# A change to a kernel

A Trainium2 kernel in raw Bass. Each change is traced through the code before it is run; then its result is given, and at the end why.

## The inputs

From the reference program:

~~~python
kernel_name = 'mk_lm_tower_d1_tok_ids2048_r4_fe0bb3'
~~~

The reference program's inputs, by name, type and shape:

~~~text
x: int32 [2, 1024]
L0_tok_hot_token_ids: int32 [8000]
L0_tok_hot_emb_w: float32 [8000, 512]
L0_tok_cold_emb_w: float32 [24000, 128]
L0_tok_proj_w: float32 [512, 128]
L0_attn_w_project: float32 [1536, 512]
L0_attn_w_out: float32 [512, 512]
L0_ffn_Wr: float32 [16, 512]
L0_ffn_bias: float32 [16]
L0_ffn_Wg: float32 [16, 512, 256]
L0_ffn_Wu: float32 [16, 512, 256]
L0_ffn_Wd: float32 [16, 256, 512]
L0_ffn_sWg: float32 [512, 256]
L0_ffn_sWu: float32 [512, 256]
L0_ffn_sWd: float32 [256, 512]
~~~

## The kernel

This version passes the check below. Parts that the changes do not touch are left out, as marked.

~~~python
from contextlib import ExitStack
import concourse.bass as bass
from concourse import mybir
F32 = mybir.dt.float32
F32R = mybir.dt.float32r
BF16 = mybir.dt.bfloat16
I32 = mybir.dt.int32
U32 = mybir.dt.uint32
ALU = mybir.AluOpType
ACT = mybir.ActivationFunctionType
AX = mybir.AxisListType
P = 128
VOCAB, NUM_HOT, NUM_COLD = 32000, 8000, 24000
BATCH, SEQ, D = 2, 1024, 512
T = BATCH * SEQ
NT = T // P
KC = D // P
LATENT = 128
HEADS, HD = 16, 32
GROUPS, GH = HEADS // 4, 4
ATT_SCALE = float(HD) ** -0.5
QT = SEQ // P
LN_EPS = 1e-5
E, TOPK, FF = 16, 2, 256
W_EPS = 1e-9
HI = VOCAB // 256
HOT_P, HOT_C = 125, 64
# ... lines 28 to 41 stand in the diff
    def __call__(self, ins):
        ins.then_inc(self.sem, 1)
        self.n = self.n + 1
        self.eng.wait_ge(self.sem, self.n)
def build(nc, a, out):
    ctx = ExitStack()
    with ctx:
        def sb(name, shape, dt=F32, where=ctx):
            return where.enter_context(nc.sbuf_tensor(name, shape, dt))
        def sem(name):
            return ctx.enter_context(nc.semaphore(name))
        ident = sb("ident", [P, P])
# ... lines 54 to 65 left out
        psum = ctx.enter_context(nc.psum_tensor("psum", [P, 8, 512], F32))
        def bank(i, n=1):
            return psum[:, i:i + n, :].rearrange("p a n -> p (a n)")
        xn2_dram = nc.dram_tensor("xn2_scratch", [T, D], F32, kind="Internal").ap()
        h_dram = nc.dram_tensor("h_scratch", [T, D], F32, kind="Internal").ap()
        xnT = sb("xnT", [P, KC, T])
        tok_ctx = ExitStack()
        tk = lambda name, shape, dt=F32: sb(name, shape, dt, tok_ctx)
        oh_hi = tk("oh_hi", [HOT_P, HOT_C, HI], BF16)
# ... lines 75 to 81 stand in the diff
        hot_lo = tk("hot_lo", [HOT_P, HOT_C])
# ... lines 83 to 94 stand in the diff
        tab_a = tk("tab_a", [HI, 512], BF16)
        tab_b = tk("tab_b", [HI, 256], BF16)
        tab_c = tk("tab_c", [HI, 1], BF16)
        tok_oh = tk("tok_oh", [P, NT, HI], BF16)
        tok_ohT = tk("tok_ohT", [HI, NT, P], BF16)
        prod = tk("prod", [P, 2, 2, 256])
        below = tk("below", [P, NT])
# ... lines 102 to 119 stand in the diff
        ak = lambda name, shape, dt=F32: sb(name, shape, dt, att_ctx)
        w_unit = ak("w_unit", [P, KC, 3 * P])
        full = ak("full", [P, 2, 512])
        part_hi = ak("part_hi", [P, 2, SEQ], F32R)
        part_lo = ak("part_lo", [P, 2, SEQ], F32R)
        q_stack, k_stack, v_unit = [], [], []
        for b in range(BATCH):
            v_unit.append(ak(f"v_unit{b}", [P, QT, P]))
# ... lines 128 to 135 left out
        z_rows = ak("z_rows", [P, 2, P])
# ... lines 137 to 242 left out
        s_wl = [sem(f"expert_loaded{i}") for i in range(WRING)]
        s_wr = sem("expert_weights_ready")
# ... lines 245 to 251 stand in the diff
        s_hi = sem("high_parts_ready")
        s_lo = sem("low_parts_ready")
        s_stack = [sem(f"stacks_loaded{b}") for b in range(BATCH)]
        s_S = sem("scores_ready")
# ... lines 256 to 264 left out
        s_AT = sem("attnT_ready")
# ... lines 266 to 278 left out
        s_zero = sem("gather_buffers_zeroed")
# ... lines 280 to 286 left out
        s_looked = sem("lookup_reduced")
        s_rows = sem("row_numbers_ready")
        s_hotg = [sem(f"hot_gathered{i}") for i in range(NT)]
        s_coldg = [sem(f"cold_gathered{i}") for i in range(NT)]
        s_coldT = sem("cold_turned")
        s_coldC = sem("cold_copied")
        s_cvec = sem("cold_projected")
        s_h = sem("h_ready")
        s_hst = sem("h_stored")
        s_var = sem("variance_ready")
        s_rstd = sem("rstd_ready")
        s_xn = sem("xn_ready")
        s_xT = sem("xn_turned")
        s_xC = sem("xnT_ready")
        block = ctx.enter_context(nc.Block())
        BATCHES = 4
        PER = NT // BATCHES
        HEAD = 16
# ... lines 305 to 310 stand in the diff
            return "dve" if k else "act"
        banks = [(i, h, k) for i in range(QT) for h in range(GH) for k in range(turned_banks(i))]
        UB = len(banks)
        UCOPY = {e: sum(copier(*x) == e for x in banks) for e in ("act", "dve")}
        def bank_no(i, h, k):
            return banks.index((i, h, k))
        def copies(e, upto):
            return sum(copier(*x) == e for x in banks[:upto])
        def wait_bank_free(pe, u, n):
            m = n - 2
            x = banks[m % UB]
# ... lines 322 to 399 stand in the diff
                t0 = b * SEQ + half * 512
                mm = pe.matmul(bank(7), w_unit[:, k, side * P:(side + 1) * P], xnT[:, k, t0:t0 + 512],
                               start=(k == 0), stop=(k == KC - 1), skip_group_check=True)
            else:
                t0 = b * SEQ + ((f - 4) * 4 + k) * P
                for c in range(KC):
                    mm = pe.matmul(bank(7)[:, k * P:(k + 1) * P], xnT[:, c, t0:t0 + P],
# ... lines 407 to 416 stand in the diff
                    c1 = min(max((i + 1) * P, c0 + 256), c0 + 512)
                    own = c0 <= i * P < c1
                    mm = pe.matmul(dst[:, c0:c1], qs, k_stack[b][:, h, c0:c1], start=True, stop=not own)
                    if own:
                        mm = pe.matmul(dst[:, i * P:(i + 1) * P], ident_bf[:, :], mask_bf[:, :], start=False,
                                       stop=True)
                mm.then_inc(s_S, 1)
            def turn(u, n):
                i, h = n // GH, n % GH
                pe.wait_ge(s_E, HEAD + u * STEPS + n + 1)
                for k in range(turned_banks(i)):
                    m = bank_no(i, h, k)
                    wait_bank_free(pe, u, m)
                    for j in range(4 * k, min(4 * k + 4, i + 1)):
# ... lines 431 to 437 stand in the diff
                pe.wait_ge(s_AT, HEAD + u * QT + i)
                for j in range(i + 1):
                    for h in range(GH):
                        pe.matmul(bank(6)[32 * h:32 * h + 32, 0:P], v_unit[b][:, j, 32 * h:32 * h + 32],
                                  probsT[i % 2][:, h, j * P:(j + 1) * P], start=(j == 0), stop=(j == i))
# ... lines 443 to 479 stand in the diff
                if copier(i, h, k) != who:
                    continue
                m = bank_no(i, h, k)
                eng.wait_ge(s_T, HEAD + u * UB + m + 1)
                eng.wait_ge(s_PV, HEAD + u * QT + i - 1)
                c0, c1 = 4 * k * P, min(4 * k + 4, i + 1) * P
                dst, src = probsT[i % 2][:, h, c0:c1], bank(4 + m % 2)[:, 0:c1 - c0]
                if who == "act":
                    eng.copy(dst, src).then_inc(s_Ca, 1)
                else:
                    eng.tensor_copy(dst, src).then_inc(s_Cd, 1)
        def att_act(act):
            def exp(u, n):
                i, h = n // GH, n % GH
                act.wait_ge(s_M, HEAD + u * STEPS + n + 1)
# ... lines 495 to 499 left out
                act.wait_ge(s_Z, HEAD + u * QT + i - 1)
# ... lines 501 to 503 left out
            def z_row(u, i):
# ... lines 505 to 534 stand in the diff
                dve.wait_ge(s_E, HEAD + u * STEPS + n - 3)
                dve.tensor_reduce(nmax[:, n % 4:n % 4 + 1], bank(2 * (n % 2), 2)[:, 0:(i + 1) * P], AX.X,
                                  ALU.min).then_inc(s_M, 1)
            def z_invert(u, i):
                dve.wait_ge(s_E, HEAD + u * STEPS + GH * i + GH)
                dve.wait_ge(s_PV, HEAD + u * QT + i - 1)
                dve.reciprocal(z_rec[:, i % 2, :], z_sum[:, i % 2, :]).then_inc(s_Zr, 1)
# ... lines 542 to 580 stand in the diff
                pool.wait_ge(s_xn, c - 1)
            pool.tensor_tensor(rstd[:, c % 2:c % 2 + 1], mv[:, c % 2, 1:2], half_neg[:, :],
                               ALU.pow).then_inc(s_rstd, 1)
        ATT_DONE = HEAD + 2 * GROUPS * QT
# ... lines 585 to 589 left out
        def moe_sp(sp):
            units = 2 * GROUPS
            sp.wait_ge(s_hst, 16 * NT)
            sp.wait_ge(s_fill, HEAD + FILLS * units)
            sp.wait_ge(s_stack[1], STACKED * GROUPS)
            sp.wait_ge(s_fact, HEAD + FILLS // 2 * units)
            sp.wait_ge(s_fdve, HEAD + FILLS // 2 * units)
            sp.wait_ge(s_S, HEAD + STEPS * (units - 1))
            sp.wait_ge(s_PV, HEAD + QT * (units - 1))
            sp.dma_start(wo[:, :, :], a["woT"]).then_inc(s_wo, 16)
            for c in range(NT):
                if c == NT - KC:
                    sp.wait_ge(s_wolo, KC)
                sp.dma_start(acc[:, c, :], h_dram[c * P:(c + 1) * P, :]).then_inc(s_hl[c], 16)
            sp.dma_start(wr[:, :, :], a["wrT"]).then_inc(s_rtw, 16)
            sp.dma_start(bias[:, :], a["bias"]).then_inc(s_rtw, 16)
            sp.wait_ge(s_AT, ATT_DONE)
# ... lines 607 to 630 left out
            sp.dma_start(out[T:T + P, :], acc[:, 0, :]).then_inc(s_pad, 16)
# ... lines 632 to 640 left out
        def moe_pool(pool):
# ... lines 642 to 647 left out
            def split_weights(c):
                w = (KC + 2) * D // NT
                part = lambda x: x.rearrange("p k n -> p (k n)")[:, c * w:(c + 1) * w]
                if c == 0:
                    pool.wait_ge(s_sw, 32)
                pool.tensor_copy(part(ws_hi[:, :, :]), part(ws_full[:, 0:KC + 2, :])).then_inc(s_wshi, 1)
                pool.wait_ge(s_wshi, c + 1)
                pool.tensor_tensor(part(ws_lo[:, :, :]), part(ws_full[:, 0:KC + 2, :]),
                                   part(ws_hi[:, :, :]).bitcast(F32), ALU.subtract).then_inc(s_wslo, 1)
            def split_rows(c):
# ... lines 658 to 664 left out
                pool.tensor_copy(hi, src).then_inc(s_xshi, 1)
                pool.wait_ge(s_xshi, c + 1)
                pool.tensor_tensor(lo, src, hi.bitcast(F32), ALU.subtract).then_inc(s_xslo, 1)
# ... lines 668 to 963 left out
        def moe_pe(pe):
# ... lines 965 to 1013 left out
            def ranks():
# ... lines 1015 to 1025 left out
                mm.then_inc(s_rank, 1)
# ... lines 1027 to 1032 left out
            def gate_up(n, p, k0, k1, lhs, rhs):
# ... lines 1034 to 1038 left out
                if k1 == KC:
                    mm.then_inc(s_gu, 1)
            def turn_gated(n, p):
# ... lines 1042 to 1046 left out
                mm.then_inc(s_gT, 1)
            def shared_down(n):
# ... lines 1049 to 1052 left out
                for k in range(2):
                    for t, (g, w) in enumerate(((gs_hi, ws_hi), (gs_lo, ws_hi), (gs_hi, ws_lo))):
                        mm = pe.matmul(bank(6 + p), g[:, p, k * P:(k + 1) * P], w[:, KC + k, :],
                                       start=(k == 0 and t == 0), stop=(k == 1 and t == 2))
                mm.then_inc(s_y, 1)
# ... lines 1058 to 1068 left out
            def turn_rows(m, s, first):
# ... lines 1070 to 1072 left out
                for k in range(KC):
                    mm = pe.transpose(bank(s)[:, k * P:(k + 1) * P], x_rows[s][:, k * P:(k + 1) * P], ident[:, :])
                mm.then_inc(s_xT2, 1)
            def routed(m, s, before, after):
                n = SHARED + 2 * m + s
                e = pe.value_load(tile_e_i[0:1, bass.ds(2 * m + s, 1)], min_val=0, max_val=E - 1)
                half = pe.snap(e % WRING)
# ... lines 1080 to 1096 left out
            def down_of(n, p, j, half):
# ... lines 1098 to 1102 left out
                for k in range(2):
                    mm = pe.matmul(bank(6 + p), gated_T[:, p, k * P:(k + 1) * P],
                                   w_dn[:, bass.ds(half, 1), k, :].rearrange("p o n -> p (o n)"), start=(k == 0),
                                   stop=(k == 1))
                mm.then_inc(s_y, 1)
# ... lines 1108 to 1120 left out
        def _(sp):
            sp.dma_start(hot_ids[:, :], a["hot_ids"]).then_inc(s_in, 16)
# ... lines 1123 to 1142 stand in the diff
        def _(pool):
            for s in (s_lo, s_hi):
                pool.sem_inc(s, HEAD)
            pool.memset(xn[:, 0, :], 0.0).then_inc(s_zeros, 1)
            for m, v in ((ident, 0.0), (ident_bf, 0.0), (tri_bf, 1.0), (mask_bf, 0.0)):
# ... lines 1148 to 1166 left out
            for m in (ident, ident_bf):
                pool.affine_select(out=m[:, :], in_=m[:, :], compare_op=ALU.not_equal, fill=1.0, base=0,
                                   pattern=[[-1, P]], channel_multiplier=1).then_inc(s_const, 1)
            pool.affine_select(out=tri_bf[:, :], in_=tri_bf[:, :], compare_op=ALU.is_gt, fill=0.0, base=0,
# ... lines 1171 to 1194 stand in the diff
        def _(act):
            for s in (s_E, s_Ca, s_fact, s_ZR):
# ... lines 1197 to 1204 left out
                                   scale=chunk1[:, c:c + 1]).then_inc(s_chunk_act, 1)
            for k in range(2):
# ... lines 1207 to 1225 stand in the diff
        def _(dve):
            for s in (s_M, s_Cd, s_Zr, s_Z, s_AT, s_fdve):
# ... lines 1228 to 1243 left out
            for c in range(HOT_C):
# ... lines 1245 to 1248 left out
                if c % 2 == 0:
                    dve.tensor_scalar(oh_lo[:, c, 1, :], iota_bf[0:HOT_P, :], hot_lo[:, c:c + 1],
                                      chunk1[:, c:c + 1], ALU.is_equal, ALU.mult).then_inc(s_chunk, 1)
# ... lines 1252 to 1271 left out
            dve.tensor_copy(tab_a[:, 0:256], seen[:, :]).then_inc(s_tab, 1)
            def look_up(c):
                s = c % 2
                if c >= 2:
                    dve.wait_ge(s_looked, 2 * (c - 1))
                dve.wait_ge(s_look, c + 1)
                for part, test, total in ((0, ALU.is_le, below), (1, ALU.is_equal, hot_no)):
                    dve.scalar_tensor_tensor(out=prod[:, s, part, :], in0=iota_bf[:, :], scalar=tok_lo[:, c:c + 1],
                                             in1=bank(4 + s)[:, 256 * part:256 * part + 256], op0=test,
                                             op1=ALU.mult, accum_out=total[:, c:c + 1]).then_inc(s_looked, 1)
            def row_numbers(k):
                r = slice(k * PER, (k + 1) * PER)
                dve.wait_ge(s_looked, 2 * (k + 1) * PER)
                step(dve.tensor_scalar(tmp_a[:, r], hot_no[:, r], 0.0, SKIP, ALU.is_equal, ALU.mult))
                step(dve.tensor_tensor(tmp_a[:, r], tmp_a[:, r], hot_no[:, r], ALU.add))
                dve.tensor_scalar(hot_row[:, r], tmp_a[:, r], -1.0, None, ALU.add).then_inc(s_dve, 1)
                step.n += 1
                step(dve.tensor_tensor(tmp_b[:, r], tok_f[:, r], below[:, r], ALU.subtract))
                step(dve.tensor_scalar(tmp_b[:, r], tmp_b[:, r], 0.0, float(NUM_COLD - 1), ALU.max, ALU.min))
                step(dve.tensor_scalar(tmp_a[:, r], hot_no[:, r], 0.0, SKIP, ALU.is_gt, ALU.mult))
                dve.tensor_tensor(cold_row[:, r], tmp_a[:, r], tmp_b[:, r], ALU.add).then_inc(s_rows, 1)
            def embed(c):
                s = c % 2
# ... lines 1295 to 1303 stand in the diff
                s = c % 2
# ... lines 1305 to 1324 stand in the diff
            for s in (s_S, s_T, s_fill, s_PV):
                pe.sem_inc(s, HEAD)
            pe.wait_ge(s_const, 9)
            for c in range(HOT_C):
# ... lines 1329 to 1331 left out
                pe.matmul(bank(0)[0:HI, :], oh_hi[:, c, :], oh_lo[:, c, :, :].rearrange("p a n -> p (a n)"),
                          start=(c == 0), stop=False, skip_group_check=True)
                mm = pe.matmul(bank(0)[0:HI, 256:512], oh_hi_row[:, c, :], oh_lo[:, c, 0, :],
                               start=False, stop=(c == HOT_C - 1), skip_group_check=True)
            mm.then_inc(s_table, 1)
            for k in range(2):
                pe.wait_ge(s_toh, 8 * k + 8)
                for c in range(8):
                    mm = pe.transpose(bank(2 + k).bitcast(BF16)[0:HI, c * P:(c + 1) * P], tok_oh[:, 8 * k + c, :],
                                      ident_bf[:, :])
                mm.then_inc(s_tohT, 1)
            pe.wait_ge(s_seen, 1)
            pe.matmul(bank(1)[0:HI, 0:1], tri_bf[0:HI, 0:HI], seen_b[:, :], start=True,
# ... lines 1345 to 1351 stand in the diff
                oh = tok_ohT[:, c, :]
                pe.matmul(b, oh, tab_a[:, :], start=True, stop=False, skip_group_check=True)
# ... lines 1354 to 1390 stand in the diff
    import numpy as np
    c = np.ascontiguousarray
    def gate_up(wg, wu):
        return c(np.concatenate([wg, wu], -1).reshape(-1, KC, P, D).transpose(0, 2, 1, 3))
    def down(wd):
        return c(wd.reshape(-1, FF // P, P, D).transpose(0, 2, 1, 3))
    return {
        "tok_ids": c(f["x"].reshape(NT, P).T),
# ... lines 1399 to 1425 left out
~~~

## The check

Each version is built for the chip and then run in the instruction-level simulator with its race detector on. The run must end, and the outputs must be finite and agree with the reference within bounds. A version can fail by a data race, a semaphore race, a deadlock, NaN or inf, wrong values, a read of memory that it has not written, or a refusal by the build. The simulator fills memory that was never written with NaN and refuses most reads of bytes that still belong to an earlier tile.

## Change 1, to the kernel above

~~~diff
--- before.py
+++ after.py
@@ -28,14 +28,16 @@
 SKIP = 100000.0
 TILES = TOPK * T // P + E - 1
 WRING = 4
-LAG = 4
+EARLY = 3
 SPLIT0 = 5
 SLOT_RING = 6
 SLOT0 = 6
-FILL0 = NT // BATCH + 3
+HALF = NT // BATCH
+FILL0 = HALF - 1
+FILL_ORDER = (0, 2, 4, 1, 3, 5)
+TOKEN_STEPS = (0, 1, 2, 4, 5, 6, 8, 9, 10, 12, 13, 14)
 PSLOTS = 2
 GATHER_AHEAD = 4
-ZERO_PARTS = 4
 class Chain:
     def __init__(self, eng, sem, start=0):
         self.eng, self.sem, self.n = eng, sem, start
@@ -75,7 +77,6 @@
         oh_hi_row = tk("oh_hi_row", [HOT_P, HOT_C, HI], BF16)
         oh_lo = tk("oh_lo", [HOT_P, HOT_C, 2, 256], BF16)
         hot_ids = tk("hot_ids", [HOT_P, HOT_C], I32)
-        tok_ids = tk("tok_ids", [P, NT], I32)
         hot_f = tk("hot_f", [HOT_P, HOT_C])
         hot_wrap = tk("hot_wrap", [HOT_P, HOT_C])
         hot_hi = tk("hot_hi", [HOT_P, HOT_C])
@@ -83,12 +84,23 @@
         hot_i = tk("hot_i", [HOT_P, 2, HOT_C], I32)
         row64 = tk("row64", [HOT_P, 1])
         chunk1 = tk("chunk1", [HOT_P, HOT_C])
+        seen = tk("seen", [HI, 256])
+        hot_row = tk("hot_row", [P, NT], I32)
+        cold_row = tk("cold_row", [P, NT], I32)
+        projT = tk("projT", [LATENT, D])
+        hot_b1 = tk("hot_b1", [P, HALF, D])
+        cold_b1 = tk("cold_b1", [P, HALF, LATENT])
+        cold_T = tk("cold_T", [P, 2, P])
+        stats = tk("stats", [P, 2, 6])
+        mv = tk("mv", [P, 2, 2])
+        rstd = tk("rstd", [P, 2])
+        xn = tk("xn", [P, 2, D])
+        tok_ids = tk("tok_ids", [P, NT], I32)
         tok_f = tk("tok_f", [P, NT])
         tok_wrap = tk("tok_wrap", [P, NT])
         tok_i = tk("tok_i", [P, 3, NT], I32)
         tok_hi = tk("tok_hi", [P, NT])
         tok_lo = tk("tok_lo", [P, NT])
-        seen = tk("seen", [HI, 256])
         seen_n = tk("seen_n", [HI, 1])
         seen_b = tk("seen_b", [HI, 1], BF16)
         rank_i = tk("rank_i", [HI, 3, 256], I32)
@@ -102,18 +114,10 @@
         hot_no = tk("hot_no", [P, NT])
         tmp_a = tk("tmp_a", [P, NT])
         tmp_b = tk("tmp_b", [P, NT])
-        hot_row = tk("hot_row", [P, NT], I32)
-        cold_row = tk("cold_row", [P, NT], I32)
-        projT = tk("projT", [LATENT, D])
-        hot_all = tk("hot_all", [P, NT, D])
-        cold_all = tk("cold_all", [P, NT, LATENT])
-        hot_vec = [hot_all[:, i, :] for i in range(NT)]
-        cold_lat = [cold_all[:, i, :] for i in range(NT)]
-        cold_T = tk("cold_T", [P, 2, P])
-        stats = tk("stats", [P, 2, 6])
-        mv = tk("mv", [P, 2, 2])
-        rstd = tk("rstd", [P, 2])
-        xn = tk("xn", [P, 2, D])
+        hot_b0 = tk("hot_b0", [P, HALF, D])
+        cold_b0 = tk("cold_b0", [P, HALF, LATENT])
+        hot_vec = [(hot_b0, hot_b1)[i // HALF][:, i % HALF, :] for i in range(NT)]
+        cold_lat = [(cold_b0, cold_b1)[i // HALF][:, i % HALF, :] for i in range(NT)]
         tok_ctx.close()
         attnT = sb("attnT", [P, GROUPS * T])
         att_ctx = ExitStack()
@@ -245,7 +249,9 @@
         s_yadd = sem("y_added")
         s_pad = sem("spare_rows_stored")
         s_out = sem("out_stored")
-        s_w = sem("unit_weights_loaded")
+        s_w = sem("unit_qk_weights_loaded")
+        s_wv = sem("unit_v_weights_loaded")
+        s_late = sem("second_half_stacks_loaded")
         s_fill = sem("projection_ready")
         s_fact = sem("projection_copied_by_act")
         s_fdve = sem("projection_copied_by_dve")
@@ -305,6 +311,11 @@
         STACKED = 16 * 8 * GH
         STEPS = QT * GH
         FILLS = 6
+        UNITS = BATCH * GROUPS
+        def group_of(u):
+            return u % GROUPS
+        def batch_of(u):
+            return u // GROUPS
         def turned_banks(i):
             return 1 if i < 4 else 2
         def copier(i, h, k):
@@ -322,78 +333,84 @@
             v = u if m >= 0 else u - 1
             e = copier(*x)
             pe.wait_ge(s_Ca if e == "act" else s_Cd, HEAD + v * UCOPY[e] + copies(e, m % UB + 1))
-        def load_w(sp, g):
-            sp.dma_start(w_unit[:, :, :], a["wqkv"][g] if isinstance(g, int) else
-                         a["wqkv"][bass.ds(g, 1), :, :, :].rearrange("o p k n -> (o p) k n")).then_inc(s_w, 16)
-        def stack(sp, u, b, sides=(0, 1), first=False):
-            if not first:
-                sp.wait_ge(s_S, HEAD + (u - 1) * STEPS)
-            for side in sides:
-                st = (q_stack, k_stack)[side][b]
-                sp.wait_ge(s_lo, HEAD + 4 * u + 2 * side + 2)
-                for r in range(4):
-                    low = r % 2 if side == 0 else r // 2
-                    src = part_lo if low else part_hi
-                    for h in range(GH):
-                        sp.dma_start(st[32 * r:32 * r + 32, h, :].bitcast(F32),
-                                     src[32 * h:32 * h + 32, side, :].bitcast(F32)).then_inc(s_stack[b], 16)
+        def load_qk(sp, u):
+            if u >= 1:
+                sp.wait_ge(s_fill, HEAD + FILLS * (u - 1) + FILL_ORDER.index(3) + 1)
+            sp.dma_start(w_unit[:, :, 0:2 * P], a["wqkv"][group_of(u)][:, :, 0:2 * P]).then_inc(s_w, 16)
+        def load_v(sp, u):
+            if u >= 1:
+                sp.wait_ge(s_fill, HEAD + FILLS * u)
+            sp.dma_start(w_unit[:, :, 2 * P:3 * P], a["wqkv"][group_of(u)][:, :, 2 * P:3 * P]).then_inc(s_wv, 16)
+        def stack_side(sp, u, side, c0, c1, landed):
+            st = (q_stack, k_stack)[side][u % 2]
+            for r in range(4):
+                low = r % 2 if side == 0 else r // 2
+                src = part_lo if low else part_hi
+                for h in range(GH):
+                    sp.dma_start(st[32 * r:32 * r + 32, h, c0:c1].bitcast(F32),
+                                 src[32 * h:32 * h + 32, side, c0:c1].bitcast(F32)).then_inc(landed, 16)
+        def first_stack(sp):
+            for half, landed in enumerate((s_stack[0], s_late)):
+                for side in range(2):
+                    sp.wait_ge(s_lo, HEAD + 2 * half + side + 1)
+                    stack_side(sp, 0, side, half * 512, half * 512 + 512, landed)
+        def stack(sp, u, side):
+            sp.wait_ge(s_S, HEAD + (u - 1) * STEPS)
+            sp.wait_ge(s_lo, HEAD + 4 * u + 2 + side + 1)
+            stack_side(sp, u, side, 0, SEQ, s_stack[u % 2])
         def att_sp(sp):
-            def group(g, last):
-                stack(sp, 2 * g + 1, 1)
-                if not last:
-                    sp.wait_ge(s_fill, HEAD + 2 * FILLS * (g + 1))
-                    load_w(sp, g + 1)
-                    stack(sp, 2 * g + 2, 0)
-            with sp.Fori(0, GROUPS - 1) as g:
-                group(g, False)
-            group(GROUPS - 1, True)
+            for u in range(1, UNITS):
+                stack(sp, u, 0)
+                if u + 1 < UNITS:
+                    load_qk(sp, u + 1)
+                stack(sp, u, 1)
+                if u + 1 < UNITS:
+                    load_v(sp, u + 1)
         def passed(pool):
             pool.sem_inc(s_passed, 1)
-        def split_part(pool, u, b, side, half, loaded):
+        def split_part(pool, u, side, half):
             c = slice(half * 512, half * 512 + 512)
-            pool.wait_ge(s_fact if side == 0 else s_fdve, HEAD + 3 * u + half + 1)
-            if loaded is not None:
-                pool.wait_ge(s_stack[1 - b], loaded)
+            part = 2 * half + side
+            pool.wait_ge((s_fact, s_fdve)[side], HEAD + 3 * u + ((1, 1), (3, 2))[half][side])
+            if u == 1 and part == 0:
+                pool.wait_ge(s_late, STACKED)
+            if u >= 1 and part == 0:
+                pool.wait_ge(s_stack[(u - 1) % 2], STACKED * ((u - 1) // 2 + 1))
             passed(pool)
             pool.tensor_copy(part_hi[:, side, c], full[:, side, :]).then_inc(s_hi, 1)
-            pool.wait_ge(s_hi, HEAD + 4 * u + 2 * side + half + 1)
+            pool.wait_ge(s_hi, HEAD + 4 * u + part + 1)
             pool.tensor_tensor(part_lo[:, side, c], full[:, side, :],
                                part_hi[:, side, c].bitcast(F32), ALU.subtract).then_inc(s_lo, 1)
         def att_pool(pool):
-            def split(u, b, loaded):
-                for side in range(2):
-                    for half in range(2):
-                        split_part(pool, u, b, side, half, loaded)
-            def group(g, last):
-                split(2 * g + 1, 1, STACKED * (g + 1))
-                if not last:
-                    split(2 * g + 2, 0, STACKED * (g + 1))
-            with pool.Fori(0, GROUPS - 1) as g:
-                group(g, False)
-            group(GROUPS - 1, True)
-        def fill_evac(eng, who, u, f, b):
+            for u in range(2, UNITS):
+                for half in range(2):
+                    for side in range(2):
+                        split_part(pool, u, side, half)
+        def fill_evac(eng, who, u, o):
+            f = FILL_ORDER[o]
             src = bank(7)
-            n = HEAD + FILLS * u + f + 1
+            n = HEAD + FILLS * u + o + 1
             if f in (0, 1) and who == "act":
                 eng.wait_ge(s_fill, n)
-                eng.wait_ge(s_lo, HEAD + 4 * u + (f if f else -2))
+                eng.wait_ge(s_lo, HEAD + 4 * u + (1 if f else -1))
                 eng.activation(full[:, 0, :], src, ACT.Copy, scale=-ATT_SCALE).then_inc(s_fact, 1)
             if f in (2, 3) and who == "dve":
                 eng.wait_ge(s_fill, n)
-                eng.wait_ge(s_lo, HEAD + 4 * u + (3 if f == 3 else 0))
+                eng.wait_ge(s_lo, HEAD + 4 * u + (2 if f == 3 else 0))
                 eng.tensor_copy(full[:, 1, :], src).then_inc(s_fdve, 1)
             if f in (4, 5) and who == ("act", "dve")[f - 4]:
                 eng.wait_ge(s_fill, n)
                 eng.wait_ge(s_PV, HEAD + (u - 1) * QT)
-                dst = v_unit[b][:, 4 * (f - 4):4 * (f - 4) + 4, :].rearrange("p a n -> p (a n)")
+                dst = v_unit[u % 2][:, 4 * (f - 4):4 * (f - 4) + 4, :].rearrange("p a n -> p (a n)")
                 if who == "act":
                     eng.copy(dst, src).then_inc(s_fact, 1)
                 else:
                     eng.tensor_copy(dst, src).then_inc(s_fdve, 1)
-        def fill_piece(pe, u, b, f, k, loads):
+        def fill_piece(pe, u, o, k):
+            f, b = FILL_ORDER[o], batch_of(u)
             if k == 0:
-                pe.wait_ge(s_w, loads)
-                copied, count = ((s_fdve, 0), (s_fact, 1), (s_fact, 2), (s_fdve, 1), (s_fdve, 2), (s_fact, 3))[f]
+                pe.wait_ge(s_w if f < 4 else s_wv, 16 * (u + 1))
+                copied, count = ((s_fdve, 0), (s_fact, 1), (s_fdve, 1), (s_fact, 2), (s_fact, 3), (s_fdve, 2))[o]
                 pe.wait_ge(copied, HEAD + 3 * u + count)
             if f < 4:
                 side, half = f // 2, f % 2
@@ -407,10 +424,40 @@
                                    w_unit[:, c, 2 * P:3 * P], start=(c == 0), stop=(c == KC - 1))
             if k == KC - 1:
                 mm.then_inc(s_fill, 1)
+        def fill_at(n):
+            o, k = (n - 2) // 5, (n - 2) % 5
+            return (o, k) if n >= 2 and o < FILLS else (None, None)
+        def token_slot(n):
+            return HALF + TOKEN_STEPS.index(n) if n in TOKEN_STEPS else None
+        def cold_turn(pe, c, bank_cols):
+            pe.wait_ge(s_coldg[c], 16)
+            if c >= 2:
+                pe.wait_ge(s_coldC, c - 1)
+            pe.transpose(bank_cols, cold_lat[c], ident[:, :]).then_inc(s_coldT, 1)
+        def cold_project(pe, t, dst):
+            pe.wait_ge(s_coldC, t + 1)
+            pe.matmul(dst, cold_T[:, t % 2, :], projT[:, :], start=True, stop=True).then_inc(s_cvec, 1)
+        def turn_norm(pe, t, dst):
+            pe.wait_ge(s_xn, t + 1)
+            for k in range(KC):
+                mm = pe.transpose(dst[:, k * P:(k + 1) * P], xn[:, t % 2, k * P:(k + 1) * P], ident[:, :])
+            mm.then_inc(s_xT, 1)
+        def cold_bank(c):
+            return bank(6)[:, (2 + c % 2) * P:(3 + c % 2) * P]
+        def norm_bank(t):
+            return bank(2 + t % 2) if t < HALF else bank(3)
+        def vec_bank(t):
+            return bank(t % 2) if t < HALF else bank(1)
         def att_pe(pe):
-            def scores(u, b, n):
+            def scores(u, n):
                 i, h = n // GH, n % GH
+                b = u % 2
                 pe.wait_ge(s_E, HEAD + u * STEPS + n - 1)
+                if u == 0 and n == STEPS // 2:
+                    pe.wait_ge(s_late, STACKED)
+                    pe.wait_ge(s_h, NT)
+                if u == 0 and n == STEPS // 2 + 1:
+                    pe.wait_ge(s_xC, NT)
                 dst = bank(2 * (n % 2), 2)
                 qs = q_stack[b][:, h, i * P:(i + 1) * P]
                 for c0 in range(0, (i + 1) * P, 512):
@@ -431,7 +478,8 @@
                         mm = pe.transpose(bank(4 + m % 2)[:, (j - 4 * k) * P:(j - 4 * k + 1) * P],
                                           probs[n % PSLOTS][:, j * P:(j + 1) * P], ident[:, :])
                     mm.then_inc(s_T, 1)
-            def heads(u, b, i):
+            def heads(u, i):
+                b = u % 2
                 last = bank_no(i, GH - 1, turned_banks(i) - 1) + 1
                 for e, s in (("act", s_Ca), ("dve", s_Cd)):
                     pe.wait_ge(s, HEAD + u * UCOPY[e] + copies(e, last))
@@ -443,37 +491,50 @@
                 pe.wait_ge(s_Z, HEAD + u * QT + i + 1)
                 pe.transpose(bank(6)[:, P:2 * P], z_inv[:, i % 2, :, :].rearrange("p h d -> p (h d)"),
                              ident[:, :]).then_inc(s_PV, 1)
-            def unit(u, b, g, prev, nxt):
+            def token_step(c):
+                if c < NT:
+                    cold_turn(pe, c, cold_bank(c))
+                if HALF <= c - 1 < NT:
+                    t = c - 1
+                    if t >= HALF + 1:
+                        pe.wait_ge(s_h, t)
+                    cold_project(pe, t, vec_bank(t))
+                if HALF <= c - 4 < NT:
+                    t = c - 4
+                    if t >= HALF + 1:
+                        pe.wait_ge(s_xC, t)
+                    turn_norm(pe, t, norm_bank(t))
+            def unit(u):
+                prev, nxt = u > 0, u + 1 < UNITS
                 for n in range(STEPS):
                     if n + 1 < STEPS:
-                        scores(u, b, n + 1)
+                        scores(u, n + 1)
                     elif nxt:
-                        first_scores(u + 1, 1 - b, g + b)
+                        first_scores(u + 1)
                     if n >= 1:
                         turn(u, n - 1)
                     elif prev:
                         turn(u - 1, STEPS - 1)
-                    if nxt and 0 <= (n - 2) // 5 < FILLS and (n - 2) % 5 < KC:
-                        fill_piece(pe, u + 1, 1 - b, (n - 2) // 5, (n - 2) % 5, 16 * (g + 1 + b))
+                    o, k = fill_at(n)
+                    if nxt and o is not None and k < KC:
+                        fill_piece(pe, u + 1, o, k)
                     if n % GH == 2:
                         if n > GH:
-                            heads(u, b, n // GH - 1)
+                            heads(u, n // GH - 1)
                         elif prev:
-                            heads(u - 1, 1 - b, QT - 1)
-            def first_scores(u, b, g):
-                pe.wait_ge(s_stack[b], STACKED * (g + 1))
+                            heads(u - 1, QT - 1)
+                    if u == 0 and token_slot(n) is not None:
+                        token_step(token_slot(n))
+            def first_scores(u):
+                pe.wait_ge(s_stack[u % 2], STACKED * (u // 2 + 1))
                 pe.wait_ge(s_fact, HEAD + 3 * u + 3)
                 pe.wait_ge(s_fdve, HEAD + 3 * u + 3)
-                scores(u, b, 0)
-            first_scores(0, 0, 0)
-            unit(0, 0, 0, False, True)
-            with pe.Fori(0, GROUPS - 1) as g:
-                unit(2 * g + 1, 1, g, True, True)
-                unit(2 * g + 2, 0, g + 1, True, True)
-            last = 2 * GROUPS - 1
-            unit(last, 1, GROUPS - 1, True, False)
-            turn(last, STEPS - 1)
-            heads(last, 1, QT - 1)
+                scores(u, 0)
+            first_scores(0)
+            for u in range(UNITS):
+                unit(u)
+            turn(UNITS - 1, STEPS - 1)
+            heads(UNITS - 1, QT - 1)
         def copy_turned(eng, who, u, n):
             i, h = n // GH, n % GH
             for k in range(turned_banks(i)):
@@ -505,30 +566,39 @@
                 act.wait_ge(s_PV, HEAD + u * QT + i + 1)
                 act.wait_ge(s_AT, HEAD + u * QT + i - 1)
                 act.copy(z_rows[:, i % 2, :], bank(6)[:, P:2 * P]).then_inc(s_ZR, 1)
-            def unit(u, b, prev, nxt):
+            def token_step(c):
+                if c < NT:
+                    cold_copy(act, c)
+                if HALF <= c - 4 < NT:
+                    norm_copy(act, c - 4)
+            def unit(u):
+                prev, nxt = u > 0, u + 1 < UNITS
                 for n in range(STEPS):
+                    if u == 0 and n >= 1 and token_slot(n - 1) is not None:
+                        token_step(token_slot(n - 1))
                     if n >= 2:
                         copy_turned(act, "act", u, n - 2)
                     elif prev:
                         copy_turned(act, "act", u - 1, STEPS + n - 2)
                     exp(u, n)
-                    if nxt and (n - 2) % 5 == 4 % 5 and 0 <= (n - 2) // 5 - 0 < FILLS:
-                        fill_evac(act, "act", u + 1, (n - 2) // 5 - 0, 1 - b)
+                    o, k = fill_at(n)
+                    if nxt and o is not None and k == KC:
+                        fill_evac(act, "act", u + 1, o)
                     if n % GH == 3:
                         if n > GH:
                             z_row(u, n // GH - 1)
                         elif prev:
                             z_row(u - 1, QT - 1)
-            unit(0, 0, False, True)
-            with act.Fori(0, GROUPS - 1) as g:
-                unit(2 * g + 1, 1, True, True)
-                unit(2 * g + 2, 0, True, True)
-            last = 2 * GROUPS - 1
-            unit(last, 1, True, False)
+            act.wait_ge(s_hst, 16 * HALF)
+            act.wait_ge(s_looked, 2 * NT)
+            act.wait_ge(s_rows, BATCHES)
+            for u in range(UNITS):
+                unit(u)
+            last = UNITS - 1
             for n in (STEPS - 2, STEPS - 1):
                 copy_turned(act, "act", last, n)
             z_row(last, QT - 1)
-        def att_dve(dve):
+        def att_dve(dve, token_step):
             def row_max(u, n):
                 i = n // GH
                 dve.wait_ge(s_S, HEAD + u * STEPS + n + 1)
@@ -542,39 +612,51 @@
                 dve.wait_ge(s_Zr, HEAD + u * QT + i + 1)
                 dve.tensor_copy(z_inv[:, i % 2, :, :],
                                 z_rec[:, i % 2, :].unsqueeze(2).to_broadcast([P, GH, HD])).then_inc(s_Z, 1)
-            def normalize(u, b, i, g):
+            def normalize(u, i):
                 dve.wait_ge(s_ZR, HEAD + u * QT + i + 1)
-                dst = attnT[:, bass.ds(g * T + (b * SEQ + i * P), P)]
-                dve.tensor_tensor(dst, bank(6)[:, 0:P], z_rows[:, i % 2, :], ALU.mult).then_inc(s_AT, 1)
-            def unit(u, b, g, pg, nxt):
+                c = group_of(u) * T + batch_of(u) * SEQ + i * P
+                dve.tensor_tensor(attnT[:, c:c + P], bank(6)[:, 0:P], z_rows[:, i % 2, :],
+                                  ALU.mult).then_inc(s_AT, 1)
+            def unit(u):
+                prev, nxt = u > 0, u + 1 < UNITS
                 for n in range(STEPS):
                     row_max(u, n)
-                    if nxt and (n - 2) % 5 == 4 % 5 and 0 <= (n - 2) // 5 - 0 < FILLS:
-                        fill_evac(dve, "dve", u + 1, (n - 2) // 5 - 0, 1 - b)
+                    o, k = fill_at(n)
+                    if nxt and o is not None and k == KC:
+                        fill_evac(dve, "dve", u + 1, o)
                     if n >= 2:
                         copy_turned(dve, "dve", u, n - 2)
-                    elif pg is not None:
+                    elif prev:
                         copy_turned(dve, "dve", u - 1, STEPS + n - 2)
                     if n % GH == 0:
                         if n:
                             z_invert(u, n // GH - 1)
-                        elif pg is not None:
+                        elif prev:
                             z_invert(u - 1, QT - 1)
                     if n % GH == 3:
                         if n > GH:
-                            normalize(u, b, n // GH - 1, g)
-                        elif pg is not None:
-                            normalize(u - 1, 1 - b, QT - 1, pg)
-            unit(0, 0, 0, None, True)
-            with dve.Fori(0, GROUPS - 1) as g:
-                unit(2 * g + 1, 1, g, g, True)
-                unit(2 * g + 2, 0, g + 1, g, True)
-            last = 2 * GROUPS - 1
-            unit(last, 1, GROUPS - 1, GROUPS - 1, False)
+                            normalize(u, n // GH - 1)
+                        elif prev:
+                            normalize(u - 1, QT - 1)
+                    if u == 0 and token_slot(n) is not None:
+                        token_step(token_slot(n))
+            dve.wait_ge(s_hst, 16 * HALF)
+            for u in range(UNITS):
+                unit(u)
+            last = UNITS - 1
             for n in (STEPS - 2, STEPS - 1):
                 copy_turned(dve, "dve", last, n)
             z_invert(last, QT - 1)
-            normalize(last, 1, QT - 1, GROUPS - 1)
+            normalize(last, QT - 1)
+        def cold_copy(act, c):
+            act.wait_ge(s_coldT, c + 1)
+            if c >= 2:
+                act.wait_ge(s_cvec, c - 1)
+            act.copy(cold_T[:, c % 2, :], cold_bank(c)).then_inc(s_coldC, 1)
+        def norm_copy(act, t):
+            act.wait_ge(s_xT, t + 1)
+            act.copy(xnT[:, :, t * P:(t + 1) * P],
+                     norm_bank(t).rearrange("p (k n) -> p k n", k=KC)).then_inc(s_xC, 1)
         def inv_std(pool, c):
             pool.wait_ge(s_var, c + 1)
             if c >= 2:
@@ -1123,20 +1205,27 @@
             sp.dma_start(tok_ids[:, :], a["tok_ids"]).then_inc(s_in, 16)
             sp.dma_start(projT[:, :], a["projT"]).then_inc(s_proj, 16)
             sp.wait_ge(s_zeros, 1)
-            per = NT // ZERO_PARTS
-            for k in range(ZERO_PARTS):
-                sp.dma_start(hot_all[:, k * per:(k + 1) * per, :],
-                             xn[:, 0, :].unsqueeze(1).to_broadcast([P, per, D])).then_inc(s_zero, 16)
-            sp.dma_start(cold_all[:, :, :],
-                         xn[:, 0, 0:LATENT].unsqueeze(1).to_broadcast([P, NT, LATENT])).then_inc(s_zero, 16)
+            for part in (hot_b0, hot_b1):
+                sp.dma_start(part[:, :, :],
+                             xn[:, 0, :].unsqueeze(1).to_broadcast([P, HALF, D])).then_inc(s_zero, 16)
+            for part in (cold_b0, cold_b1):
+                sp.dma_start(part[:, :, :],
+                             xn[:, 0, 0:LATENT].unsqueeze(1).to_broadcast([P, HALF, LATENT])).then_inc(s_zero, 16)
             sp.wait_ge(s_table, 1)
-            load_w(sp, 0)
-            for c in range(NT):
+            load_qk(sp, 0)
+            load_v(sp, 0)
+            def store_h(c):
                 sp.wait_ge(s_h, c + 1)
-                sp.dma_start(h_dram[c * P:(c + 1) * P, :], hot_vec[c][:, :]).then_inc(s_hst, 16)
-                if c == NT - LAG:
-                    stack(sp, 0, 0, (0,), first=True)
-            stack(sp, 0, 0, (1,), first=True)
+                sp.dma_start(h_dram[c * P:(c + 1) * P, :], hot_vec[c]).then_inc(s_hst, 16)
+            for c in range(HALF):
+                store_h(c)
+            first_stack(sp)
+            load_qk(sp, 1)
+            load_v(sp, 1)
+            for c in range(HALF, NT):
+                store_h(c)
+            sp.wait_ge(s_xC, NT)
+            sp.wait_ge(s_hst, 16 * NT)
             att_sp(sp)
             moe_sp(sp)
         @block.gpsimd
@@ -1171,24 +1260,37 @@
                                pattern=[[1, P]], channel_multiplier=-1).then_inc(s_const, 1)
             pool.affine_select(out=mask_bf[:, :], in_=mask_bf[:, :], compare_op=ALU.is_ge, fill=1e9, base=0,
                                pattern=[[-1, P]], channel_multiplier=1).then_inc(s_const, 1)
-            pool.wait_ge(s_zero, 16 * (ZERO_PARTS + 1))
-            for c in range(NT):
+            pool.wait_ge(s_zero, 16 * 4)
+            def fetch(c):
                 pool.wait_ge(s_rows, c // PER + 1)
                 pool.indirect_dma_start(
-                    out=cold_lat[c][:, :], out_offset=None, in_=a["cold_emb"],
+                    out=cold_lat[c], out_offset=None, in_=a["cold_emb"],
                     in_offset=bass.IndirectOffsetOnAxis(ap=cold_row[:, c:c + 1], axis=0),
                     bounds_check=NUM_COLD - 1, oob_is_err=False).then_inc(s_coldg[c], 16)
                 pool.indirect_dma_start(
-                    out=hot_vec[c][:, :], out_offset=None, in_=a["hot_emb"],
+                    out=hot_vec[c], out_offset=None, in_=a["hot_emb"],
                     in_offset=bass.IndirectOffsetOnAxis(ap=hot_row[:, c:c + 1], axis=0),
                     bounds_check=NUM_HOT - 1, oob_is_err=False).then_inc(s_hotg[c], 16)
-                if c >= LAG + 1:
-                    inv_std(pool, c - LAG - 1)
-            for c in range(NT - LAG - 1, NT):
+            for c in range(HALF):
+                fetch(c)
+                if c >= EARLY:
+                    inv_std(pool, c - EARLY)
+            for c in range(HALF - EARLY, HALF):
                 inv_std(pool, c)
-                if c < NT - 1:
-                    half = c - NT + LAG + 1
-                    split_part(pool, 0, 0, half // 2, half % 2, None)
+            for half in range(2):
+                for side in range(2):
+                    split_part(pool, 0, side, half)
+                    fetch(HALF + 4 * half + 2 * side)
+                    fetch(HALF + 4 * half + 2 * side + 1)
+            for c in range(HALF, HALF + 4):
+                inv_std(pool, c)
+            split_part(pool, 1, 0, 0)
+            for c in range(HALF + 4, HALF + 7):
+                inv_std(pool, c)
+            split_part(pool, 1, 1, 0)
+            inv_std(pool, NT - 1)
+            split_part(pool, 1, 0, 1)
+            split_part(pool, 1, 1, 1)
             att_pool(pool)
             moe_pool(pool)
         @block.scalar
@@ -1207,19 +1309,15 @@
                 act.wait_ge(s_tohT, k + 1)
                 act.copy(tok_ohT[:, 8 * k:8 * k + 8, :].rearrange("p a n -> p (a n)"),
                          bank(2 + k).bitcast(BF16)[0:HI, :]).then_inc(s_tohC, 1)
-            for c in range(NT + 3):
-                if c < NT:
-                    act.wait_ge(s_coldT, c + 1)
-                    if c >= 2:
-                        act.wait_ge(s_cvec, c - 1)
-                    act.copy(cold_T[:, c % 2, :], bank(6 if c % 2 else 0)[:, 0:P]).then_inc(s_coldC, 1)
+            for c in range(HALF + 3):
+                if c < HALF:
+                    cold_copy(act, c)
                 if c >= 3:
-                    t = c - 3
-                    act.wait_ge(s_xT, t + 1)
-                    act.copy(xnT[:, :, t * P:(t + 1) * P],
-                             bank(2 + t % 2).rearrange("p (k n) -> p k n", k=KC)).then_inc(s_xC, 1)
+                    norm_copy(act, c - 3)
                 if 0 <= c - FILL0 < FILLS:
-                    fill_evac(act, "act", 0, c - FILL0, 0)
+                    fill_evac(act, "act", 0, c - FILL0)
+            for o in range(HALF + 3 - FILL0, FILLS):
+                fill_evac(act, "act", 0, o)
             att_act(act)
             moe_act(act)
         @block.vector
@@ -1295,9 +1393,9 @@
                 dve.wait_ge(s_cvec, c + 1)
                 dve.wait_ge(s_hotg[c], 16)
                 hv = hot_vec[c]
-                dve.tensor_tensor(hv[:, :], hv[:, :], bank(5 if s else 1), ALU.add).then_inc(s_h, 1)
+                dve.tensor_tensor(hv, hv, vec_bank(c), ALU.add).then_inc(s_h, 1)
                 dve.wait_ge(s_h, c + 1)
-                step(dve.bn_stats(stats[:, s, :], hv[:, :]))
+                step(dve.bn_stats(stats[:, s, :], hv))
                 step(dve.bn_aggr(mv[:, s, :], stats[:, s, :]))
                 dve.tensor_scalar(mv[:, s, 1:2], mv[:, s, 1:2], LN_EPS, None, ALU.add).then_inc(s_var, 1)
             def norm(c):
@@ -1305,20 +1403,34 @@
                 dve.wait_ge(s_rstd, c + 1)
                 if c >= 2:
                     dve.wait_ge(s_xT, c - 1)
-                dve.tensor_scalar(xn[:, s, :], hot_vec[c][:, :], mv[:, s, 0:1], rstd[:, s:s + 1],
+                dve.tensor_scalar(xn[:, s, :], hot_vec[c], mv[:, s, 0:1], rstd[:, s:s + 1],
                                   ALU.subtract, ALU.mult).then_inc(s_xn, 1)
-            for k in range(BATCHES):
-                for c in range(k * PER, (k + 1) * PER):
-                    look_up(c)
-                row_numbers(k)
-            for c in range(NT + 1):
-                if c < NT:
+            for c in range(HALF):
+                look_up(c)
+                if (c + 1) % PER == 0:
+                    row_numbers(c // PER)
+            for c in range(HALF + 1):
+                if c < HALF:
                     embed(c)
                 if c >= 1:
                     norm(c - 1)
-                if 0 <= c + 1 - FILL0 < FILLS:
-                    fill_evac(dve, "dve", 0, c + 1 - FILL0, 0)
-            att_dve(dve)
+                if c >= FILL0:
+                    fill_evac(dve, "dve", 0, c - FILL0)
+                if c >= PER:
+                    look_up(PER + c)
+                if c == HALF - 1:
+                    row_numbers(2)
+            for c in range(HALF + PER + 1, NT):
+                look_up(c)
+            row_numbers(3)
+            for o in range(HALF + 1 - FILL0, FILLS):
+                fill_evac(dve, "dve", 0, o)
+            def token_step(c):
+                if HALF <= c - 1 < NT:
+                    embed(c - 1)
+                if HALF <= c - 2 < NT:
+                    norm(c - 2)
+            att_dve(dve, token_step)
             moe_dve(dve)
         @block.tensor
         def _(pe):
@@ -1345,7 +1457,7 @@
                       stop=True).then_inc(s_base, 1)
             pe.wait_ge(s_tab, 1)
             pe.wait_ge(s_tohC, 2)
-            for c in range(NT):
+            def look(c):
                 if c >= 2:
                     pe.wait_ge(s_looked, 2 * (c - 1))
                 b = bank(4 + c % 2)
@@ -1354,37 +1466,31 @@
                 pe.matmul(b[:, 256:512], oh, tab_b[:, :], start=False, stop=False, skip_group_check=True)
                 pe.matmul(b[:, 0:1], oh, tab_c[:, :], start=False, stop=True,
                           skip_group_check=True).then_inc(s_look, 1)
+            for c in range(HALF):
+                look(c)
             pe.wait_ge(s_proj, 16)
-            for c in range(NT + 3):
-                if c < NT:
-                    pe.wait_ge(s_coldg[c], 16)
-                    if c >= 2:
-                        pe.wait_ge(s_coldC, c - 1)
-                    pe.transpose(bank(6 if c % 2 else 0)[:, 0:P], cold_lat[c][:, :],
-                                 ident[:, :]).then_inc(s_coldT, 1)
-                if 1 <= c <= NT:
-                    t = c - 1
-                    pe.wait_ge(s_coldC, t + 1)
-                    if t == 1:
-                        pe.wait_ge(s_looked, 2 * NT)
-                    if t >= 2:
-                        pe.wait_ge(s_h, t - 1)
-                    pe.matmul(bank(5 if t % 2 else 1), cold_T[:, t % 2, :], projT[:, :], start=True,
-                              stop=True).then_inc(s_cvec, 1)
+            for c in range(HALF + 3):
+                if c < HALF:
+                    cold_turn(pe, c, cold_bank(c))
+                if 1 <= c <= HALF:
+                    if c >= 3:
+                        pe.wait_ge(s_h, c - 2)
+                    cold_project(pe, c - 1, vec_bank(c - 1))
+                if c >= PER:
+                    look(PER + c)
                 if c >= 3:
                     t = c - 3
-                    pe.wait_ge(s_xn, t + 1)
                     if t >= 2:
                         pe.wait_ge(s_xC, t - 1)
+                    turn_norm(pe, t, norm_bank(t))
+                if 0 <= c - FILL0 < FILLS:
+                    pe.wait_ge(s_xC, HALF // 2 if c - FILL0 < FILLS // 2 else HALF)
                     for k in range(KC):
-                        mm = pe.transpose(bank(2 + t % 2)[:, k * P:(k + 1) * P], xn[:, t % 2, k * P:(k + 1) * P],
-                                          ident[:, :])
-                    mm.then_inc(s_xT, 1)
-                if 0 <= c - FILL0 < FILLS:
-                    pe.wait_ge(s_xC, NT // BATCH)
-                    for k in range(KC):
-                        fill_piece(pe, 0, 0, c - FILL0, k, 16)
-            pe.wait_ge(s_xC, NT)
+                        fill_piece(pe, 0, c - FILL0, k)
+            look(NT - 1)
+            for o in range(HALF + 3 - FILL0, FILLS):
+                for k in range(KC):
+                    fill_piece(pe, 0, o, k)
             att_pe(pe)
             moe_pe(pe)
 def layouts(f):
~~~

### Trace

1. Hunks in order.
 - Constants: LAG and ZERO_PARTS go; EARLY=3, HALF=NT//BATCH=8, FILL0=7, FILL_ORDER and TOKEN_STEPS come.
 - `tk` allocations are reordered; `hot_all`/`cold_all` split into `hot_b0/b1` and `cold_b0/b1`.
 - Semaphores `s_wv`, `s_late` are added.
 - Unit mapping: `group_of`, `batch_of`.
 - SP: `load_qk`, `load_v`, `first_stack`, `stack`. Pool: `split_part`. ACT/DVE: `fill_evac`. PE: `fill_piece`.
 - `cold_bank` (bank 6, columns 256:512), `norm_bank` (2/3, then 3), `vec_bank` (0/1, then 1).
 - Attention loops are unrolled; unit 0 takes token steps 8..19 on PE, ACT, DVE.
 - The SP, Pool, ACT, DVE and PE head phases now run half the tokens before attention.

2. SBUF reuse. `tok_ctx.close()` precedes `attnT`, so token bytes lie under attention bytes. Per partition from the common base: oh_hi 0..16000, oh_hi_row ..32000, oh_lo ..97536, small tiles and `seen` to about 100.6 K, row numbers, projT to about 102.8 K, hot_b1 to about 119.2 K, cold_b1 to about 123.3 K, xn to about 128.5 K. Attention: attnT ..32768, w_unit ..38912, full ..43008, part_hi/part_lo ..59392. Lines 128 to 135 are left out; if each batch holds v (4096) and two 16384-byte stacks, unit 0 ends at 96256 (inside oh_lo) and unit 1's stacks span 100352..133120. Do unit 1's stacks overwrite live hot_b1 or xn? SP issues `sp.wait_ge(s_xC, NT)` and `sp.wait_ge(s_hst, 16 * NT)` before `att_sp(sp)`, so the last reads are over. Later tiles (probs and the like) fall on the tables and hot_b0; ACT waits `s_hst` 128, `s_looked` 32 and `s_rows` 4 first. On the visible sizes this holds.

3. Semaphore totals. STACKED=16*8*4=512. `first_stack` issues per half 2 sides * 16 DMAs * 16 = 512: on `s_stack[0]` for half 0, on `s_late` for half 1. `first_scores(0)` waits 512; scores n=16 waits `s_late` 512, and n<16 reads only columns below 512. The totals agree. Odd units give `s_stack[1]` 4*512, as `moe_sp` expects.

4. Fill order (0,2,4,1,3,5). Act evacuates f=0,4,1 and DVE f=2,3,5. The `copied` list asks (fdve,0),(fact,1),(fdve,1),(fact,2),(fact,3),(fdve,2): each names the previous evacuation of bank 7. Split waits ((1,1),(3,2)): f=0 is fact 1, f=2 fdve 1, f=1 fact 3, f=3 fdve 2. Right.

5. Deadlock in the head? PE trip c=7: turn_norm(4), then fill o=0 waits s_xC 4; ACT at c=7 has done norm_copy(4) before fill_evac. PE c=10: look(14) needs look_up(12), issued by DVE at c=8 after fill_evac o=1, which needs only PE c=8. Fill o=3 waits s_xC 8; turn_norm(7) was issued on that trip and ACT copies it at c=10 before its own evacuation. The tail look(15) needs look_up(13), which DVE reaches at once. No cycle.

6. Deadlock in unit 0? PE n=1, c=9: cold_project(8) waits s_coldC 9, done by ACT at its n=1 start, which needs only exp(0). PE n=5, c=12: turn_norm(8) waits s_xn 9; DVE does norm(8) at n=2 after Pool's inv_std(8), which follows all eight fetches. Last: c=19 at n=14 turns norm 15; ACT copies it at n=15. Scores 16 and 17 then wait s_h 16 and s_xC 16. No cycle.

7. Banks 1 and 3 in unit 0: scores for n<16 write only banks 0 and 2, and row_max reads at most 512 columns. At n=16 `pe.wait_ge(s_h, NT)` frees bank 1; at n=17 `pe.wait_ge(s_xC, NT)` frees bank 3. Between tokens, `pe.wait_ge(s_h, t)` and `pe.wait_ge(s_xC, t)` serialise each bank. These are sound.

8. Bank 6, head phase. Does anything order cold_turn(1) with cold_copy(0)? `cold_bank(0)` is bank 6 columns 256:384, `cold_bank(1)` is bank 6 columns 384:512. Trip c=0: PE waits s_coldg[0], transposes into 256:384, s_coldT=1. ACT then runs `act.copy(cold_T[:, c % 2, :], cold_bank(c))`, reading bank 6. Trip c=1: PE waits s_coldg[1]; `if c >= 2` skips the s_coldC wait; it transposes into bank 6 at once. The wait on s_coldC 1 comes only afterwards, in `cold_project(pe, 0, ...)`.

9. Same question for c=2: PE has passed s_coldC 1 twice over, but copy 1 needs s_coldC 2, which is not waited before cold_turn(2). Does c=1's project cover it? It waits t+1 = 1 only. So cold_copy(1) on ACT and cold_turn(2) on PE stay unordered, and so on for c=3..7, except where another wait happens to cover them: at c=5, turn_norm(1) on trip 4 waits s_xn 2, which follows h 2 and cvec 2 and so reaches only copy 1. Nothing covers copy c-1. The removed line used `bank(6 if c % 2 else 0)`, two different banks, under the same two-deep wait.

10. Do disjoint columns help? The Trainium skill, on PSUM, states that a TensorE write with a ScalarE read in one bank and quadrant collides even at disjoint columns, gives wrong data and an error, and must be guarded by bank and quadrant. Both accesses cover all 128 partitions, so all four quadrants are shared.

11. Bank 6 in unit 0. Heads(0) at n=6 leaves columns 0:256 for z_row(0) and normalize(0) at n=7. ACT does cold_copy(13) at the start of its n=7, so z_row follows cold_turn(13). At n=8 PE's cold_turn(14) has only s_E HEAD+8, meaning exp(7), and s_coldC 13; z_row(0) comes after exp(7) on ACT, and normalize(0) after row_max(7) on DVE. Neither is ordered with that write to bank 6. This is a second pair of the same kind. cold_turn(15) has s_E HEAD+9, hence row_max(8), after normalize(0): ordered there.

12. Remaining places. Zeroing: Pool waits `16 * 4` for four DMAs; xn slot 0 is rewritten only after that. `inv_std` slots are guarded by s_xn. New operands keep their engines; GpSimd touches no PSUM.

13. Weighing. Counts, reuse and progress hold on the printed lines. The unguarded pair on bank 6, cold_turn(c) against cold_copy(c-1) from c=1, is met first; the unit-0 pair follows. Whether the detector works by bank rather than byte is the doubt left. The forecast is a PSUM bank conflict.

Verdict before the run: it fails with a data race (chance of passing: 36 in 100).

### Result

The version failed with a data race.

~~~text
PsumBankConflict: PSUM bank conflict (core 0): PE WRITE(psum) and the earlier Activation READ(psum) both use PSUM bank 6, partitions 0-31, and nothing orders them: the earlier instruction is Activation instruction #99 and engine PE is only synchronized with Activation instructions through #98.
Prior Instruction I-2012 : ACT TensorCopy wait:S[cold_turned]>=1 out=[dt.float32@cold_T_set:[[256, 128], [1, 128]]] in=[dt.float32@psum_set+3328:[[4096, 128], [1, 128]]]  update:S[cold_copied]++1
Current Instruction I-7729 :  PE Matmult wait:S[cold_gathered1]>=16 out=[dt.float32@psum_set+3456:[[4096, 128], [1, 128]]] in=[dt.float32@ident_set:[[128, 128], [1, 128]], dt.float32@cold_b0_set+128:[[1024, 128], [1, 128]]] start_tensor_calc=True stop_tensor_calc=True is_transpose=True tile_size=(128, 128) tile_position=(0, 0)  update:S[cold_turned]++1
~~~

## Trying a fix

Steps 8 and 9: Activation #99, I-2012, is `cold_copy(0)` at psum+3328; PE's I-7729 is `cold_turn(1)` at +3456, both in bank 6. Step 11's pair is mended too, with `heads(0)` against `cold_copy(12)` and `heads(1)` against `cold_copy(15)`.

~~~diff
--- before.py
+++ after.py
@@ -432,6 +432,6 @@
         def cold_turn(pe, c, bank_cols):
             pe.wait_ge(s_coldg[c], 16)
-            if c >= 2:
-                pe.wait_ge(s_coldC, c - 1)
+            if c >= 1:
+                pe.wait_ge(s_coldC, c)
             pe.transpose(bank_cols, cold_lat[c], ident[:, :]).then_inc(s_coldT, 1)
         def cold_project(pe, t, dst):
@@ -482,4 +482,6 @@
                 b = u % 2
                 last = bank_no(i, GH - 1, turned_banks(i) - 1) + 1
+                if u == 0 and i < 2:
+                    pe.wait_ge(s_coldC, HALF + 5 + 3 * i)
                 for e, s in (("act", s_Ca), ("dve", s_Cd)):
                     pe.wait_ge(s, HEAD + u * UCOPY[e] + copies(e, last))
@@ -493,4 +495,6 @@
                              ident[:, :]).then_inc(s_PV, 1)
             def token_step(c):
+                if HALF + 6 <= c < NT:
+                    pe.wait_ge(s_AT, HEAD + 1)
                 if c < NT:
                     cold_turn(pe, c, cold_bank(c))
~~~

Each turn now follows the previous copy. `heads(0)` at n=6 waits for 13 copies, `heads(1)` at n=10 for 16, exactly the turns PE has issued by then. `cold_turn(14)` at n=8 waits for `normalize(0)`, which also follows `z_row(0)`. ACT and DVE reach these points from earlier PE work, so no cycle appears. The remaining risk is a fault hidden later, in left-out address or bank use. Chance of passing: 77 in 100.

The patched version passed the check.

The pass confirms that nothing left in bank 6 is reported as unordered; the patched version was not run on a chip. The patch cures the fault and keeps the change. It gives up the overlap of each cold turn with the previous copy. No run tested the waits in `heads` and `token_step` alone. `HALF + 5 + 3 * i` holds only for the present `TOKEN_STEPS`, so a new schedule needs it recounted. No further printed place needs mending.

## Why change 1 failed

Two engines may not use one PSUM bank and quadrant with nothing ordering them, and disjoint columns do not help. The message and the Trainium skill's PSUM page both give this rule.

Before the change, `bank(6 if c % 2 else 0)` kept consecutive turns in different banks, so the wait for copy c - 2 sufficed.

The skill page measured TensorE writes against ScalarE reads colliding at disjoint columns, with error 1004 and wrong reads, so on a chip the copy can read wrong data if the two overlap in time (not run).

The trace in hindsight. Step 8 decided it, and steps 9 and 10 extend it to later trips and to disjoint columns. The message bears out the bank rule, which settles step 13's doubt about byte or bank.

Recounted, one detail is false: step 9 says that `s_xn` 2 reaches only copy 1, but DVE runs `embed(2)` before `norm(1)`, so it reaches copy 2. On PE's trip 4, `cold_project(3)` waits for `s_coldC` 4, which is copy 3, so copy 4 is still uncovered at c=5 and the step's conclusion stands.

Step 11's second pair, `cold_turn(14)` against `z_row(0)` and `normalize(0)`, holds in the code but was not reported, since the run stopped at the first fault. The step missed the two `heads` pairs that the try names. The patched version orders all of these.

Step 2 assumed the stack sizes and later tiles in left-out lines; its printed sums recount correctly.

To carry over. When a change moves double-buffered PSUM slots from two banks into two column ranges of one bank, in the same quadrants, recheck the reuse wait: it must cover the previous copy by another engine, not the one two back. Then check every other user of that bank and those quadrants as well.
